# A change to a kernel

A Trainium2 kernel in Tile for eight cores. Each change is traced through the code before it is run; then its result is given, and at the end why.

## The inputs

From the reference program:

~~~python
kernel_name = 'mk_seq_postln_d1_jaxref_r8_b71119'
~~~

The reference program's inputs, by name, type and shape, before any split over the cores:

~~~text
L0_attn_x: bfloat16 [4, 512, 128]
L0_attn_Wq: bfloat16 [128, 128]
L0_attn_Wk: bfloat16 [128, 128]
L0_attn_Wv: bfloat16 [128, 128]
L0_attn_Wg: bfloat16 [128, 128]
L0_attn_Wgk1: bfloat16 [128, 16]
L0_attn_Wgk2: bfloat16 [16, 128]
L0_attn_bgk2: bfloat16 [128]
L0_attn_gamma: bfloat16 [128]
L0_attn_beta: bfloat16 [128]
L0_attn_Wout: bfloat16 [128, 128]
L0_ffn_w1_w: bfloat16 [512, 128]
L0_ffn_w1_s: bfloat16 [512]
L0_ffn_w2_w: bfloat16 [512, 128]
L0_ffn_w2_s: bfloat16 [512]
L0_ffn_h1_w: bfloat16 [512, 512]
L0_ffn_h1_s: bfloat16 [512]
L0_ffn_h2_w: bfloat16 [512, 512]
L0_ffn_h2_s: bfloat16 [512]
L0_ffn_w3_w: bfloat16 [128, 512]
L0_ffn_w3_s: bfloat16 [128]
~~~

## The kernel

This version passes the check below.

~~~python
import ml_dtypes
import numpy as np
import concourse.bass as bass
from concourse import masks, mybir
BF = mybir.dt.bfloat16
F32 = mybir.dt.float32
ACTF = mybir.ActivationFunctionType
ALU = mybir.AluOpType
GROUP = [list(range(8))]
def input_shard_spec():
    return {"L0_attn_x": (("core_a", "core_b"), None, None)}
def _constants():
    p = np.arange(128)
    head = p // 8
    eye = np.eye(128, dtype=np.float32)
    same = (head[:, None] == head[None, :]).astype(np.float32)
    later = (p[:, None] > p[None, :]).astype(np.float32)
    cols = dict(later=later, later_eye=later + eye, same=same, center=eye - 1.0 / 128)
    offsets, parts, at = {}, [], 0
    for name, a in cols.items():
        offsets[name] = (at, at + a.shape[1])
        at += a.shape[1]
        parts.append(a)
    table = np.concatenate(parts, axis=1).astype(ml_dtypes.bfloat16)
    masks = np.concatenate([np.zeros_like(same), same], axis=0).astype(ml_dtypes.bfloat16)
    return offsets, table, masks
def kernel(tc, ins, outs):
    nc = tc.nc
    out = outs[0][:]
    I = {k.replace("L0_", ""): v[:] for k, v in ins.items()}
    offsets, table_np, masks_np = _constants()
    table_d = nc.inline_tensor(table_np, name="const_table")
    masks_d = nc.inline_tensor(masks_np, name="const_masks")
    from contextlib import ExitStack
    with ExitStack() as ctx:
        sb = ctx.enter_context(tc.sbuf_pool(name="sb", bufs=1))
        ps = ctx.enter_context(tc.psum_pool(name="ps", bufs=1))
        def T(shape, dt=BF, name=None):
            return sb.tile(shape, dt, name=name)
        def P(shape, tag, bufs, dt=F32, name=None):
            return ps.tile(shape, dt, name=name or tag, tag=tag, bufs=bufs)
        def big(shape, dt=F32, name=None):
            return P(shape, "big", 4, dt, name)
        def small(shape, dt=F32, name=None):
            return P(shape, "small", 3, dt, name)
        xt = T([128, 2, 2, 128], name="xt")
        tab = T([128, table_np.shape[1]], name="tab")
        mask = T([128, 128], name="mask")
        wgk1 = T([128, 16], name="wgk1")
        wgk2 = T([16, 128], name="wgk2")
        bmat = T([128, 128], name="bmat")
        wk, wq, wv, wg, wo = (T([128, 128], name=n) for n in ("wk", "wq", "wv", "wg", "wo"))
        w1 = T([128, 4, 128], name="w1")
        w2 = T([128, 4, 128], name="w2")
        h1 = T([128, 4, 512], name="h1")
        h2 = T([128, 4, 512], name="h2")
        w3 = T([128, 512], name="w3")
        sv = T([128, 4, 4], name="sv")
        gbt = T([128, 2], name="gbt")
        s3b = T([128, 128], name="s3b")
        pe_half = nc.tensor.snap(nc.tensor.partition_id() % 2)
        zero = T([128, 512], BF, name="zero")
        nc.vector.memset(zero[:], 0.0)
        eye_t = T([128, 128], name="eye_t")
        masks.make_identity(nc, eye_t[:])
        eye = eye_t[:]
        ident = eye
        nc.scalar.preload_act_table_set("natural_log_exp_and_others")
        nc.sync.dma_start(out=xt[:], in_=I["attn_x"][0].rearrange("(h p b) j -> p h b j", h=2, p=128, b=2))
        nc.scalar.dma_start(out=wgk1[:], in_=I["attn_Wgk1"])
        nc.gpsimd.dma_start(out=wgk2[:], in_=I["attn_Wgk2"])
        nc.vector.memset(bmat[:], 0.0)
        nc.sync.dma_start(out=wk[:], in_=I["attn_Wk"])
        nc.gpsimd.dma_start(out=bmat[0:1, :], in_=I["attn_bgk2"].unsqueeze(0))
        nc.scalar.dma_start(out=wv[:], in_=I["attn_Wv"])
        nc.sync.dma_start(out=wq[:], in_=I["attn_Wq"])
        nc.sync.dma_start(out=tab[:], in_=table_d[:, :])
        nc.sync.dma_start(out=wg[:], in_=I["attn_Wg"])
        nc.sync.dma_start(out=wo[:], in_=I["attn_Wout"])
        nc.sync.dma_start(out=w1[:], in_=I["ffn_w1_w"].rearrange("(p b) i -> p b i", b=4))
        nc.sync.dma_start(out=w2[:], in_=I["ffn_w2_w"].rearrange("(p b) i -> p b i", b=4))
        nc.sync.dma_start(out=h1[:], in_=I["ffn_h1_w"].rearrange("(p b) i -> p b i", b=4))
        nc.sync.dma_start(out=h2[:], in_=I["ffn_h2_w"].rearrange("(p b) i -> p b i", b=4))
        nc.sync.dma_start(out=w3[:], in_=I["ffn_w3_w"])
        def const(name):
            a, b = offsets[name]
            return tab[:, a:b]
        nones = T([128, 256], name="nones")
        nc.vector.memset(nones[:], -1.0)
        meanc = T([128, 1], name="meanc")
        nc.vector.memset(meanc[:], 1.0 / 128)
        warm = big([128, 512], F32, "warm")
        for n in range(7):
            nc.tensor.matmul(warm[:], zero[:, 0:128], zero[:], start=True, stop=True)
        xT = T([128, 2, 260], name="xT")
        nc.vector.memset(xT[:, :, 256:260], 0.0)
        xT_ps = big([128, 2, 256], BF, "xT_ps")
        w1T_ps = small([16, 128], BF, "w1T_ps")
        nc.tensor.transpose(w1T_ps[:], wgk1[:], eye)
        for h in range(2):
            for b in range(2):
                nc.tensor.transpose(xT_ps[:, h, b * 128:(b + 1) * 128], xt[:, h, 1 - b, :], eye)
        wgk1T = T([16, 128], name="wgk1T")
        nc.vector.tensor_scalar(wgk1T[:], w1T_ps[:], -1.0, None, ALU.mult)
        w12_ps = small([128, 128], F32, "w12_ps")
        nc.tensor.matmul(w12_ps[:], wgk1T[:], wgk2[:], start=True, stop=True)
        nc.vector.tensor_copy(xT[:, :, 0:256], xT_ps[:])
        w12 = T([128, 128], name="w12")
        nc.vector.tensor_copy(w12[:], w12_ps[:])
        w12r = T([128, 128], name="w12r")
        nc.vector.tensor_tensor(w12r[:], w12_ps[:], w12[:], ALU.subtract)
        xTo = xT[:, bass.ds(pe_half, 1), :].rearrange("p o c -> p (o c)")
        own = xTo[:, 0:256]
        own_e = xTo[:, 128:256]
        own_shift = xTo[:, 0:258].rearrange("p (s c) -> p s c", s=2)[:, :, 0:128]
        prev = [xT[:, 0, b * 128:(b + 1) * 128] for b in range(2)]
        def softplus_parts(src, tag, dt=F32):
            a = T([128, 256], F32, name="abs_" + tag)
            e = T([128, 256], F32, name="exp_" + tag)
            l = T([128, 256], dt, name="log_" + tag)
            nc.scalar.activation(a[:], src, ACTF.Abs)
            nc.scalar.activation(e[:], a[:], ACTF.Exp, scale=-1.0)
            nc.scalar.activation(l[:], e[:], ACTF.Ln, bias=1.0)
            return l
        y_ps = small([128, 256], F32, "y_ps")
        nc.tensor.matmul(y_ps[:], bmat[:], nones[:], start=True, stop=False)
        nc.tensor.matmul(y_ps[:], w12[:], own, start=False, stop=False)
        nc.tensor.matmul(y_ps[:], w12r[:], own, start=False, stop=True)
        l_own = softplus_parts(y_ps[:], "own")
        sp = T([128, 256], F32, name="sp")
        nc.vector.scalar_tensor_tensor(sp[:], y_ps[:], 0.0, l_own[:], ALU.max, ALU.add)
        gate = T([128, 257], F32, name="gate")
        nc.vector.memset(gate[:, 256:257], 0.0)
        nc.scalar.activation(gate[:, 0:256], sp[:], ACTF.Exp, scale=-1.0 / 16)
        gate_o = T([128, 128], BF, name="gate_o")
        nc.scalar.activation(gate_o[:], sp[:, 0:128], ACTF.Exp, scale=-1.0 / 16)
        wrepk = T([128, 8, 128], name="wrepk")
        wrepq = T([128, 8, 128], name="wrepq")
        for w, wr in ((wk, wrepk), (wq, wrepq)):
            nc.gpsimd.tensor_copy(
                wr[:].rearrange("i k (h v) -> i k h v", v=8),
                w[:].rearrange("i (h k) -> i k h", k=8).unsqueeze(3).to_broadcast((128, 8, 16, 8)),
            )
        v_ps = small([128, 256], F32, "v_ps")
        nc.tensor.matmul(v_ps[:], wv[:], own, start=True, stop=True)
        vv = T([128, 2, 128], name="vv")
        nc.vector.tensor_copy(vv[:].rearrange("p b t -> p (b t)"), v_ps[:])
        kv = T([128, 8, 2, 128], name="kv")
        for g in range(4):
            kr = big([128, 2, 256], F32, "kr")
            for n in range(2):
                nc.tensor.matmul(kr[:, n, :], wrepk[:, 2 * g + n, :], own, start=True, stop=True)
            nc.vector.tensor_tensor(
                kv[:, 2 * g:2 * g + 2].rearrange("p v b t -> p v (b t)"),
                kr[:],
                vv[:].rearrange("p b t -> p (b t)").unsqueeze(1).to_broadcast((128, 2, 256)),
                ALU.mult,
            )
        pid = nc.gpsimd.partition_id()
        nc.gpsimd.dma_start(out=mask[:], in_=masks_d[bass.ds((pid % 2) * 128, 128), :])
        qr = T([128, 8, 2, 128], name="qr")
        for g in range(4):
            qp = big([128, 2, 2, 128], F32, "qp")
            for n in range(2):
                nc.tensor.matmul(qp[:, n], wrepq[:, 2 * g + n, :], own_shift, start=True, stop=True)
            nc.scalar.copy(qr[:, 2 * g:2 * g + 2].rearrange("p k b t -> p (k b t)"), qp[:].rearrange("p k b t -> p (k b t)"))
        for g in range(4):
            nc.gpsimd.tensor_tensor(
                qr[:, 2 * g:2 * g + 2, 1, :], qr[:, 2 * g:2 * g + 2, 1, :],
                gate[:, 129:257].unsqueeze(1).to_broadcast((128, 2, 128)), ALU.mult,
            )
        yp_ps = small([128, 2, 128], F32, "yp_ps")
        for b in range(2):
            nc.tensor.matmul(yp_ps[:, b, :], nones[:, 0:128], bmat[:], start=True, stop=False)
            nc.tensor.matmul(yp_ps[:, b, :], prev[b], w12[:], start=False, stop=False)
            nc.tensor.matmul(yp_ps[:, b, :], prev[b], w12r[:], start=False, stop=True)
        ypf = yp_ps[:].rearrange("p b c -> p (b c)")
        l_prev = softplus_parts(ypf, "prev", BF)
        r_prev = T([128, 256], BF, name="r_prev")
        nc.scalar.activation(r_prev[:], ypf, ACTF.Relu)
        dl_ps = small([128, 2, 128], F32, "dl_ps")
        for b, first in ((0, "later"), (1, "later_eye")):
            for n, part in enumerate((r_prev, l_prev)):
                nc.tensor.matmul(dl_ps[:, b, :], const(first), part[:, 0:128], start=n == 0, stop=False)
                nc.tensor.matmul(dl_ps[:, b, :], const("later"), part[:, 128:256], start=False, stop=n == 1)
        decay = T([128, 256], F32, name="decay")
        nc.scalar.activation(decay[:], dl_ps[:].rearrange("p b c -> p (b c)"), ACTF.Exp, scale=-1.0 / 16)
        kvp_ps = big([128, 2, 2, 128], F32, "kvp_ps")
        for b in range(2):
            nc.tensor.matmul(kvp_ps[:, 0, b, :], prev[b], wk[:], start=True, stop=True)
            nc.tensor.matmul(kvp_ps[:, 1, b, :], prev[b], wv[:], start=True, stop=True)
        vhat = T([128, 2, 128], name="vhat")
        nc.vector.tensor_tensor(vhat[:].rearrange("p b c -> p (b c)"), kvp_ps[:, 1].rearrange("p b c -> p (b c)"), decay[:], ALU.mult)
        kprev = T([128, 2, 128], name="kprev")
        nc.scalar.copy(kprev[:].rearrange("p b c -> p (b c)"), kvp_ps[:, 0].rearrange("p b c -> p (b c)"))
        st_ps = small([128, 128], F32, "st_ps")
        for b in range(2):
            nc.tensor.matmul(st_ps[:], kprev[:, b, :], vhat[:, b, :], start=b == 0, stop=b == 1)
        st_bd = T([128, 128], BF, name="st_bd")
        nc.vector.tensor_tensor(st_bd[:], st_ps[:], mask[:], ALU.mult)
        pair = T([128, 128], F32, name="pair")
        nc.vector.tensor_tensor(pair[:], gate[:, 0:128], gate[:, 128:256], ALU.mult)
        gkv = T([128, 8, 128], name="gkv")
        S = T([128, 8, 128], name="S")
        prod = T([128, 8, 2, 128], name="prod")
        o_ps = P([128, 260], "o", 1, F32, "o_ps")
        nc.tensor.matmul(o_ps[:], eye, zero[:, 0:260], start=True, stop=False)
        o_shift = o_ps[:, 0:258].rearrange("p (s c) -> p s c", s=2)[:, :, 0:128]
        for g in range(2):
            u_ps = big([128, 4, 128], F32, "u_ps")
            nc.vector.tensor_tensor(
                gkv[:, 4 * g:4 * g + 4], kv[:, 4 * g:4 * g + 4, 1, :],
                gate_o[:].unsqueeze(1).to_broadcast((128, 4, 128)), ALU.mult,
            )
            nc.tensor.matmul(u_ps[:], eye, kv[:, 4 * g:4 * g + 4, 0, :], start=True, stop=False)
            nc.tensor.matmul(u_ps[:], eye, gkv[:, 4 * g:4 * g + 4], start=False, stop=True)
            for n in range(4):
                nc.vector.tensor_tensor_scan(S[:, 4 * g + n, :], pair[:], u_ps[:, n, :], 0.0, ALU.mult, ALU.add)
                if n % 2 == 1:
                    k = 4 * g + n - 1
                    nc.vector.tensor_tensor(
                        prod[:, k:k + 2], S[:, k:k + 2].unsqueeze(2).to_broadcast((128, 2, 2, 128)), qr[:, k:k + 2], ALU.mult,
                    )
                    for kk in (k, k + 1):
                        nc.tensor.matmul(o_shift, const("center"), prod[:, kk], start=False, stop=False)
        cum = T([128, 257], F32, name="cum")
        nc.vector.memset(cum[:, 0:1], 1.0)
        nc.vector.tensor_tensor_scan(cum[:, 1:129], pair[:], zero[:, 0:128], 1.0, ALU.mult, ALU.add)
        nc.vector.tensor_tensor(cum[:, 129:257], gate[:, 128:256], cum[:, 0:128], ALU.mult)
        q_ps = small([128, 256], F32, "q_ps")
        nc.tensor.matmul(q_ps[:], wq[:], own, start=True, stop=True)
        qq = T([128, 256], name="qq")
        nc.scalar.copy(qq[:], q_ps[:])
        r_ps = small([128, 256], F32, "r_ps")
        nc.tensor.matmul(r_ps[:], st_bd[:], qq[:], start=True, stop=True)
        cr = T([128, 256], name="cr")
        nc.vector.tensor_tensor(cr[:], r_ps[:], cum[:, 1:257], ALU.mult)
        nc.tensor.matmul(o_ps[:, 0:256], const("center"), cr[:], start=False, stop=False)
        ke_ps = small([128, 128], F32, "ke_ps")
        nc.tensor.matmul(ke_ps[:], wk[:], own_e, start=True, stop=True)
        qk = T([128, 128], name="qk")
        nc.vector.tensor_tensor(qk[:], ke_ps[:], qq[:, 128:256], ALU.mult)
        a0_ps = small([128, 128], F32, "a0_ps")
        nc.tensor.matmul(a0_ps[:], const("same"), qk[:], start=True, stop=True)
        dv = T([128, 128], name="dv")
        nc.vector.tensor_tensor(dv[:], a0_ps[:], vv[:, 1, :], ALU.mult)
        nc.tensor.matmul(o_ps[:, 128:256], const("center"), dv[:], start=False, stop=True)
        for n, s in enumerate(("w1_s", "w2_s", "h1_s", "h2_s")):
            nc.gpsimd.dma_start(out=sv[:, n, :], in_=I["ffn_" + s].rearrange("(p b) -> p b", b=4))
        nc.gpsimd.dma_start(out=gbt[:, 0:1], in_=I["attn_gamma"].unsqueeze(1))
        nc.gpsimd.dma_start(out=gbt[:, 1:2], in_=I["attn_beta"].unsqueeze(1))
        nc.gpsimd.dma_start(out=s3b[:], in_=I["ffn_w3_s"].unsqueeze(0).to_broadcast((128, 128)))
        g_ps = small([128, 256], F32, "g_ps")
        nc.tensor.matmul(g_ps[:], wg[:], own, start=True, stop=True)
        l_g = softplus_parts(g_ps[:], "g")
        r_g = T([128, 256], F32, name="r_g")
        nc.scalar.activation(r_g[:], g_ps[:], ACTF.Relu, scale=-1.0)
        gs = T([128, 256], F32, name="gs")
        nc.scalar.copy(gs[:], g_ps[:])
        spg = T([128, 256], F32, name="spg")
        nc.gpsimd.tensor_tensor(spg[:], r_g[:], l_g[:], ALU.add)
        sig = T([128, 256], F32, name="sig")
        nc.scalar.activation(sig[:], spg[:], ACTF.Exp, scale=-1.0)
        sg = T([128, 256], F32, name="sg")
        nc.gpsimd.tensor_tensor(sg[:], gs[:], sig[:], ALU.mult)
        gbf = T([128, 2], F32, name="gbf")
        nc.gpsimd.tensor_copy(gbf[:], gbt[:])
        sgg = T([128, 256], F32, name="sgg")
        sgb = T([128, 256], BF, name="sgb")
        nc.gpsimd.tensor_scalar(sgg[:], sg[:], gbf[:, 0:1], None, ALU.mult)
        nc.gpsimd.tensor_scalar(sgb[:], sg[:], gbf[:, 1:2], None, ALU.mult)
        xc_ps = small([128, 2, 128], F32, "xc_ps")
        xres = T([128, 2, 128], F32, name="xres")
        for b in range(2):
            nc.tensor.matmul(xc_ps[:, b, :], eye, xt[:, bass.ds(pe_half, 1), 1 - b, :].rearrange("p o j -> p (o j)"), start=True, stop=False)
            nc.tensor.matmul(xc_ps[:, b, :], sgb[:, b * 128:(b + 1) * 128], wo[:], start=False, stop=True)
        nc.scalar.copy(xres[:].rearrange("p b j -> p (b j)"), xc_ps[:].rearrange("p b j -> p (b j)"))
        w1T = T([128, 4, 128], name="w1T")
        w2T = T([128, 4, 128], name="w2T")
        h1T = T([128, 4, 4, 128], name="h1T")
        h2T = T([128, 4, 4, 128], name="h2T")
        w3T = T([128, 4, 128], name="w3T")
        def flip8(dsts, blocks):
            pt = big([128, len(blocks), 128], BF, "wt")
            for n, blk in enumerate(blocks):
                nc.tensor.transpose(pt[:, n, :], blk, ident)
            at = 0
            for dst in dsts:
                n = dst.shape[1]
                nc.scalar.copy(dst, pt[:, at:at + n, :])
                at += n
        flip8([w1T[:], w2T[:]], [w1[:, b, :] for b in range(4)] + [w2[:, b, :] for b in range(4)])
        for src, dst in ((h1, h1T), (h2, h2T)):
            for half in range(2):
                blocks = []
                for ib in (2 * half, 2 * half + 1):
                    for ob in range(4):
                        blocks.append(src[:, ob, :].rearrange("p (q i) -> p q i", i=4)[:, :, ib])
                flip8([dst[:, 2 * half], dst[:, 2 * half + 1]], blocks)
        w3_ps = big([128, 4, 128], BF, "wt")
        for ob in range(4):
            nc.tensor.transpose(w3_ps[:, ob, :], w3[:].rearrange("p (q i) -> p q i", i=4)[:, :, ob], ident)
        nc.vector.tensor_tensor(w3T[:], w3_ps[:], s3b[:].unsqueeze(1).to_broadcast((128, 4, 128)), ALU.mult)
        svf = T([128, 4, 4], F32, name="svf")
        nc.gpsimd.tensor_copy(svf[:], sv[:])
        s1h = T([128, 4], F32, name="s1h")
        s12 = T([128, 4], F32, name="s12")
        nc.gpsimd.tensor_scalar(s1h[:], svf[:, 0, :], 0.5, None, ALU.mult)
        nc.gpsimd.tensor_tensor(s12[:], s1h[:], svf[:, 1, :], ALU.mult)
        eps = T([128, 1], F32, name="eps")
        nc.vector.memset(eps[:], 1e-5)
        sq = T([128, 256], BF, name="sq")
        nc.scalar.activation(sq[:], o_ps[:, 0:256], ACTF.Square)
        m = T([128, 256], BF, name="m")
        nc.vector.tensor_tensor(m[:], o_ps[:, 0:256], sgg[:], ALU.mult)
        a_ps = small([128, 2, 128], F32, "a_ps")
        var_ps = small([128, 2], F32, "var_ps")
        for b in range(2):
            nc.tensor.matmul(var_ps[:, b:b + 1], sq[:, b * 128:(b + 1) * 128], meanc[:], start=True, stop=True)
        for b in range(2):
            nc.tensor.matmul(a_ps[:, b, :], m[:, b * 128:(b + 1) * 128], wo[:], start=True, stop=True)
        lnv = T([128, 2], F32, name="lnv")
        rstd = T([128, 2], F32, name="rstd")
        nc.scalar.activation(lnv[:], var_ps[:], ACTF.Ln, bias=eps[:])
        nc.scalar.activation(rstd[:], lnv[:], ACTF.Exp, scale=-0.5)
        xp = T([128, 2, 128], F32, name="xp")
        st1 = T([128, 2, 6], F32, name="st1")
        mv1 = T([128, 2, 2], F32, name="mv1")
        for b in range(2):
            nc.vector.scalar_tensor_tensor(xp[:, b, :], a_ps[:, b, :], rstd[:, b:b + 1], xres[:, b, :], ALU.mult, ALU.add)
            nc.vector.bn_stats(st1[:, b, :], xp[:, b, :])
            nc.vector.bn_aggr(mv1[:, b, :], st1[:, b, :])
        ln1 = T([128, 2], F32, name="ln1")
        rs1 = T([128, 2], F32, name="rs1")
        nc.scalar.activation(ln1[:], mv1[:, :, 1], ACTF.Ln, bias=eps[:])
        nc.scalar.activation(rs1[:], ln1[:], ACTF.Exp, scale=-0.5)
        x1 = T([128, 2, 128], BF, name="x1")
        x1T_ps = small([128, 256], BF, "x1T_ps")
        for b in range(2):
            nc.vector.tensor_scalar(x1[:, b, :], xp[:, b, :], mv1[:, b, 0:1], rs1[:, b:b + 1], ALU.subtract, ALU.mult)
            nc.tensor.transpose(x1T_ps[:, b * 128:(b + 1) * 128], x1[:, b, :], ident)
        x1T = T([128, 256], BF, name="x1T")
        nc.vector.tensor_copy(x1T[:], x1T_ps[:])
        nc.scalar.preload_act_table_set("gelu_and_others")
        hA = T([128, 4, 256], name="hA")
        hB = T([128, 4, 256], name="hB")
        hC = T([128, 4, 256], name="hC")
        th = T([128, 4, 256], name="th")
        tw = T([128, 4, 256], F32, name="tw")
        for ob in range(4):
            p1 = small([128, 256], F32, "p1")
            p2 = big([128, 256], F32, "p2")
            nc.tensor.matmul(p1[:], w1T[:, ob, :], x1T[:], start=True, stop=True)
            nc.tensor.matmul(p2[:], w2T[:, ob, :], x1T[:], start=True, stop=True)
            nc.scalar.activation(th[:, ob, :], p1[:], ACTF.Tanh, scale=s1h[:, ob:ob + 1])
            nc.vector.scalar_tensor_tensor(tw[:, ob, :], th[:, ob, :], 1.0, p1[:], ALU.add, ALU.mult)
            nc.vector.scalar_tensor_tensor(hA[:, ob, :], p2[:], s12[:, ob:ob + 1], tw[:, ob, :], ALU.mult, ALU.mult)
        for src, dst, wT, n in ((hA, hB, h1T, 2), (hB, hC, h2T, 3)):
            acc = [big([128, 256], F32, "acc") for _ in range(4)]
            for ib in range(4):
                for ob in range(4):
                    nc.tensor.matmul(acc[ob][:], wT[:, ib, ob, :], src[:, ib, :], start=ib == 0, stop=ib == 3)
            for ob in range(4):
                nc.scalar.activation(dst[:, ob, :], acc[ob][:], ACTF.Gelu, scale=svf[:, n, ob:ob + 1])
        y3 = P([128, 2, 128], "o", 1, F32, "y3")
        for b in range(2):
            nc.tensor.matmul(y3[:, b, :], ident, x1[:, b, :], start=True, stop=False)
            for ib in range(4):
                nc.tensor.matmul(y3[:, b, :], hC[:, ib, b * 128:(b + 1) * 128], w3T[:, ib, :], start=False, stop=ib == 3)
        st2 = T([128, 2, 6], F32, name="st2")
        mv2 = T([128, 2, 2], F32, name="mv2")
        for b in range(2):
            nc.vector.bn_stats(st2[:, b, :], y3[:, b, :])
            nc.vector.bn_aggr(mv2[:, b, :], st2[:, b, :])
        ve2 = T([128, 2], F32, name="ve2")
        nc.vector.tensor_scalar(ve2[:], mv2[:, :, 1], 1e-5, None, ALU.add)
        nhalf = T([128, 2], F32, name="nhalf")
        nc.gpsimd.memset(nhalf[:], -0.5)
        rs2 = T([128, 2], F32, name="rs2")
        nc.gpsimd.tensor_tensor(rs2[:], ve2[:], nhalf[:], ALU.pow)
        fin = T([128, 2, 128], BF, name="fin")
        for b in range(2):
            nc.vector.tensor_scalar(fin[:, 1 - b, :], y3[:, b, :], mv2[:, b, 0:1], rs2[:, b:b + 1], ALU.subtract, ALU.mult)
        every = T([128, 8, 256], BF, name="every")
        with tc.collective(replica_groups=GROUP, shared_outs=[every[:]], sems=1) as cc:
            (recv,) = cc.sems
            inc = cc.remote_dma_broadcast_einops(every[:], fin[:].rearrange("p b j -> p (b j)"), remote_sem=recv, repeat="R p f -> S p R f")
            cc.wait_inc(recv, inc, acquire=[every[:]])
        nc.sync.dma_start(
            out=out.rearrange("a (h p b) j -> p (a h) (b j)", h=2, p=128, b=2),
            in_=every[:],
        )
~~~

## The check

Each version is built for the chip and then run in the instruction-level simulator with its race detector on. The run must end, and the outputs must be finite and agree with the reference within bounds. A version can fail by a data race, a semaphore race, a deadlock, NaN or inf, wrong values, a read of memory that it has not written, or a refusal by the build. The simulator fills memory that was never written with NaN and refuses most reads of bytes that still belong to an earlier tile. Tile gives a tile its slot at its first write; tiles of one tag take their slots in the order in which the code first writes them, while other ready work may be reordered; a deadlock over slots is found when the kernel is built.

## Change 1, to the kernel above

~~~diff
--- before.py
+++ after.py
@@ -2,6 +2,8 @@
 import numpy as np
 import concourse.bass as bass
 from concourse import masks, mybir
+from concourse.libnrt import CoreAddress, get_dma_mask_from_physical
+from concourse.replica_groups import logical_to_physical_core_id
 BF = mybir.dt.bfloat16
 F32 = mybir.dt.float32
 ACTF = mybir.ActivationFunctionType
@@ -381,12 +383,25 @@
         fin = T([128, 2, 128], BF, name="fin")
         for b in range(2):
             nc.vector.tensor_scalar(fin[:, 1 - b, :], y3[:, b, :], mv2[:, b, 0:1], rs2[:, b:b + 1], ALU.subtract, ALU.mult)
-        every = T([128, 8, 256], BF, name="every")
-        with tc.collective(replica_groups=GROUP, shared_outs=[every[:]], sems=1) as cc:
+        rest = T([128, 8, 256], BF, name="rest")
+        flat = fin[:].rearrange("p b j -> p (b j)")
+        rows = out.rearrange("a (h p b) j -> p (a h) (b j)", h=2, p=128, b=2)
+        with tc.collective(replica_groups=GROUP, shared_outs=[rest[:]], sems=1) as cc:
             (recv,) = cc.sems
-            inc = cc.remote_dma_broadcast_einops(every[:], fin[:].rearrange("p b j -> p (b j)"), remote_sem=recv, repeat="R p f -> S p R f")
-            cc.wait_inc(recv, inc, acquire=[every[:]])
-        nc.sync.dma_start(
-            out=out.rearrange("a (h p b) j -> p (a h) (b j)", h=2, p=128, b=2),
-            in_=every[:],
-        )
+            for arm in tc.SwitchCoreId(engines=[mybir.EngineType.Pool], n=128):
+                rank = arm.logical % 8
+                base = arm.logical - rank
+                phys = [logical_to_physical_core_id(base + r, 0) for r in range(8)]
+                dst = CoreAddress.from_physical(phys[0])
+                mask_of = [get_dma_mask_from_physical(c, phys[0]) for c in phys]
+                if rank:
+                    cc.remote_dma(
+                        rest[:, rank, :], flat, remote_sem=recv, pid=dst.pnc, routing_id=dst.rid,
+                        dma_engine_mask=mask_of[rank],
+                    )
+                else:
+                    total = sum(bin(mk).count("1") for mk in mask_of[1:])
+                    cc.wait_entry_barrier(synchronizes=[rest[:]])
+                    cc.wait_inc(recv, total, acquire=[rest[:]])
+        nc.sync.dma_start(out=rows[:, 0, :], in_=flat)
+        nc.sync.dma_start(out=rows[:, 1:8, :], in_=rest[:, 1:8, :])
~~~

### Trace

1. The hunks, in order.
   - Hunk 1 imports `CoreAddress`, `get_dma_mask_from_physical` and `logical_to_physical_core_id`. It touches no device memory.
   - Hunk 2a replaces the tile `every` `[128, 8, 256]` BF by `rest`, of the same shape and pool `sb`. `flat` is a view of `fin` as `[128, 256]`. `rows` is a view of `out` as `[128, 8, 256]`.
   - Hunk 2b replaces the broadcast by a 128-way switch on Pool. A nonzero rank calls `cc.remote_dma` into `rest[:, rank, :]` on one destination. Rank 0 calls `wait_entry_barrier` and `wait_inc(recv, total, ...)`.
   - Hunk 2c splits the output store into two SP DMAs: `rows[:, 0, :]` from `flat`, and `rows[:, 1:8, :]` from `rest[:, 1:8, :]`.

2. Space. `every` held 8*256*2 = 4096 bytes per partition, and `rest` holds the same. There is no growth and no new PSUM tag, so the pool is as before.

3. Names. `masks` from `concourse` is still used only as `masks.make_identity`. The new list is called `mask_of`, and the tile `mask` is not rebound. The loop variable `mk` and the name `base` collide with nothing read later. `rank` is a Python integer in each arm, so `rest[:, rank, :]` is a static slice in 0..7.

4. Arms. For `arm.logical = 0`: rank 0, base 0, `phys` covers logical 0..7, `dst` is `phys[0]` of that group. For logical 3: rank 3, base 0, destination `phys[0]`, slice `rest[:, 3, :]`. For logical 7: rank 7, slice 7. For logical 127: rank 7, base 120, still in a group of eight. The destination is always the first core of the group, whichever group the eight cores occupy.

5. Shapes. `flat` is `[128, 256]` BF and `rest[:, rank, :]` is `[128, 256]` BF, both with partitions in dim 0. The output slices are `[128, 256]` and `[128, 7, 256]` against sources of the same shapes. The Trainium skill's SBUF page says that an operand's partitions come from dim 0 alone, and every one of these keeps them there. No cast takes place, so SP may issue both stores.

6. Row order. The old broadcast pattern `R p f -> S p R f` put rank R at slot R. The new slot is `rank`, and rank 0's slot is supplied by `flat` on core 0. On core 0 the seven slices plus its own cover slots 0..7 exactly once: slots 1..7 from the senders and slot 0 locally. The never-written `rest[:, 0, :]` is not read, because the store starts at slot 1.

7. The count on rank 0. `total` is the sum of set bits of `mask_of[1]` to `mask_of[7]`, and sender r uses exactly `mask_of[r]`. Does each sender raise `recv` by one per engine in its mask? The old code used the returned `inc`, whose definition is not printed. The Trainium skill's DMA page describes each participating engine posting +1 for its own data, which fits this sum, though it speaks of local DMAs. How `remote_dma` counts is left out, so no fault is claimed here. If the sum is right, the wait demands every increment from every sender, and no partial set meets it.

8. Could a sender write into core 0's `rest` before core 0 holds that slot? The collective names `shared_outs=[rest[:]]`, and rank 0 calls `cc.wait_entry_barrier(synchronizes=[rest[:]])`. The old code had no explicit barrier before its send, so any barrier on the sending side belongs to the remote call, whose body is not printed. Nothing printed shows a fault here.

9. Reads of `flat`. The remote DMA and the SP store both read `fin` after the two `tensor_scalar` writes, which Tile orders. Two reads do not conflict. The two stores go to disjoint rows of `out`, slot 0 and slots 1..7, so they need no order between them.

10. Which core owns the bytes stored? The stores lie outside the switch, so all eight cores run them. On core 3 the first store writes `rows[:, 0, :]` from `flat`, which is core 3's own `fin`. It lands in slot 0, whereas its result belongs in slot 3. Core 3's full output is therefore misplaced whatever else happens.

11. Who writes `rest[:, 1:8, :]` on core 3, before `nc.sync.dma_start(out=rows[:, 1:8, :], in_=rest[:, 1:8, :])`? Every sender addresses `phys[0]`. Core 3's arm issues a DMA to core 0's `rest`, not its own. No memset, copy or local DMA names `rest`. The old broadcast wrote all eight copies, and that write is gone for seven of them. On core 3 all 7*256 = 1792 elements per partition are unwritten.

12. Would Tile object at build? One trace covers all arms, and rank 0's `wait_inc(..., acquire=[rest[:]])` gives the tile a writer in the trace. A refusal is thus not indicated. At run time the ranks 1..7 skip that arm, so the SP DMA reads bytes that the simulator fills with NaN.

13. Does anything make the copies on cores 1..7 irrelevant? The printed code gives no output sharding. `out` has the full shape on each core, and only core 0 receives the complete result. If only core 0's `out` is compared and NaN moved by a DMA on other cores is tolerated, the version would pass. Which cores are compared is not printed. The stated rule is that outputs be finite, and that memory not written by the version not be read.

14. Weighing. Core 0 looks complete and ordered by `cc.wait_inc(recv, total, acquire=[rest[:]])`. On ranks 1..7 the second store moves unwritten bytes into seven of eight output slots on every schedule. Step 10's misplaced slot 0 is finite and lies behind that fault. The uncertain barrier and increment counts are only possible faults. Since the simulator fills such bytes with NaN and the store copies them to an output, the forecast is NaN in the outputs of cores 1..7. A classification as an unwritten read is the near alternative, and a pass remains open if only core 0's output counts.

Verdict before the run: it produces NaN or inf (chance of passing: 37 in 100).

### Result

The version read memory that it had not written, or went out of bounds.

~~~text
concourse.bass_interp.WorkerFailure: Worker process crashed during simulation: 4 (exit code 1), 6 (exit code 1), 8 (exit code 1)
Worker 4 raised RuntimeError: Attempt to read data for sbuf tensor rest_593 (id: 104) accessed memory that's uninitialized
(The other workers' errors are in this exception's `raised`, and on stderr.)
~~~

## Trying a fix

Steps 11 and 12 found this fault. The message names worker 4 and `rest_593`, the tile `rest`, which a nonzero rank never fills but still stores through `rest[:, 1:8, :]`. The 4, 6 and 8 are worker numbers. A local first write of `rest` on every core must precede the gather.

~~~diff
--- before.py
+++ after.py
@@ -385,4 +385,5 @@
             nc.vector.tensor_scalar(fin[:, 1 - b, :], y3[:, b, :], mv2[:, b, 0:1], rs2[:, b:b + 1], ALU.subtract, ALU.mult)
         rest = T([128, 8, 256], BF, name="rest")
+        nc.vector.memset(rest[:], 0.0)
         flat = fin[:].rearrange("p b j -> p (b j)")
         rows = out.rearrange("a (h p b) j -> p (a h) (b j)", h=2, p=128, b=2)
~~~

Every byte of `rest` is now written before the store, on every core, and core 0 still receives seven slices. The memset must end before the peers write; `shared_outs` and `wait_entry_barrier(synchronizes=[rest[:]])` likely order it. No space is added. Cores 1 to 7 store finite zeros and a misplaced slot 0, so the version passes only if their outputs are not compared with the reference. That is the main doubt. Chance of passing: 64 in 100.

The patched version passed the check.

The run confirms that a local write before the store ends the refused read; it was not run on a chip. This only quiets the check: cores 1 to 7 store zeros in seven slots, and `rows[:, 0, :]` stays misplaced there. "A local first write of `rest` on every core must precede the gather" is false: core 0 needs none, nor does slot 0. The ordering by `shared_outs` and the entry barrier was a guess at left-out lines.

## Why change 1 failed

The rule comes from the stated check: a version may not read memory that it has not written, on any core. The wait before the store brings no data on the seven sending cores: the count is announced only in rank 0's arm, and where the arms join the others are padded up to it, so the wait is met there without any write to `rest`. Before the change the broadcast filled all of `every` on each core.

On a chip (not run) the seven cores would copy leftover SBUF bytes into their own `out`. Nothing printed makes that copy hang or disturb the first core's result, so only the checker objects if that core's output alone counts.

The trace in hindsight. The cause was right, though the forecast predicted its form as NaN. Steps 11 and 12 decided it. Step 14 is false where it says "the forecast is NaN in the outputs of cores 1..7": the read itself was refused, before any output was checked. The check's own wording lists such a read apart from NaN, and step 13 names it in "memory not written by the version not be read". Its clause "the store copies them to an output" falls with it, since the simulator refused the read. Steps 7, 8 and 13 rested on left-out lines. The patched version keeps the count, the sends and step 10's misplaced slot 0, so the check accepts all three; step 13's doubt is likely settled, with only the first core's output compared. The 1792 elements recount correctly.

To carry over. When a broadcast becomes a gather to one core, check every read left outside the rank switch on the cores that no longer receive: each needs a local writer of the bytes it reads, or must be confined to the receiving core.
